# A change to a kernel

A Trainium2 kernel in raw Bass. Each change is traced through the code before it is run; then its result is given, and at the end why.

## The inputs

From the reference program:

~~~python
kernel_name = 'mk_early_fusion_d1_tok_img768_r4_32d4cd'
~~~

The reference program's inputs, by name, type and shape:

~~~text
x: float32 [8, 3, 64, 64]
txt: float32 [8, 128, 192]
L0_tok_W0: float32 [64, 48]
L0_tok_b0: float32 [64]
L0_tok_W1: float32 [64, 192]
L0_tok_b1: float32 [64]
L0_tok_W2: float32 [64, 768]
L0_tok_b2: float32 [64]
L0_tok_Wf: float32 [192, 192]
L0_tok_bf: float32 [192]
L0_tok_idx0: int32 [4096]
L0_tok_idx1: int32 [1024]
L0_tok_idx2: int32 [256]
L0_attn_w_qkv: float32 [12, 3, 192, 64]
L0_attn_w_o: float32 [768, 192]
L0_ffn_Wr: float32 [8, 192]
L0_ffn_Wi: float32 [8, 768, 192]
L0_ffn_bi: float32 [8, 768]
L0_ffn_Wo: float32 [8, 192, 768]
L0_ffn_bo: float32 [8, 192]
~~~

## The kernel

This version passes the check below. Parts that the changes do not touch are left out, as marked.

~~~python
from contextlib import ExitStack
import numpy as np
import concourse.bass as bass
from concourse import mybir
F32 = mybir.dt.float32
F32R = mybir.dt.float32r
I32 = mybir.dt.int32
U32 = mybir.dt.uint32
ALU = mybir.AluOpType
ACT = mybir.ActivationFunctionType
AX_X = mybir.AxisListType.X
# ... lines 12 to 17 stand in the diff
D = 192
KH = D // 2
MT = SEQ // P
NT = B * MT
NTOK = NT * P
HEADS, DH = 12, 64
NPAIR = HEADS // 2
DI = HEADS * DH
EMB = 64
E = 8
# ... lines 28 to 30 left out
REGION = NTOK + P
NBLK = 2 * NT + E
NBLK_LOADED = NBLK + 4
SPARE = NBLK_LOADED - 2 * NT
SLOTS = E * REGION + SPARE * P
ROW = D + 2
EPS = 1e-5
PRIMED = 1
class FillCount:
    def __init__(self, engine, free=None):
        self.engine, self.free = engine, free
        self.n, self.step_start, self.before, self.batch_first = [0, 0], [0, 0], None, None
    def enter_loop(self):
        self.before, self.n = self.n, [0, 0]
    def leave_loop(self):
        self.n = [self.before[j] + (B - 1) * self.n[j] for j in range(2)]
        self.before = None
    def count(self, j, b, n, per_batch):
        return n if self.before is None else (b - 1) * per_batch[j] + self.before[j] + n
    def done(self, j, b):
        return self.count(j, b, self.n[j], self.per_batch)
    def next(self, j, b):
        self.engine.wait_ge(self.free[j], self.done(j, b) + PRIMED)
        self.n[j] += 1
        return j
    def settled(self, b):
        for j in range(2):
            self.engine.wait_ge(self.free[j], self.done(j, b) + PRIMED)
    def settled_before_step(self, b):
        for j in range(2):
            self.engine.wait_ge(self.free[j], self.count(j, b, self.step_start[j], self.per_batch) + PRIMED)
    per_batch = (14, 13)
# ... lines 63 to 70 stand in the diff
    def sem(name):
        return ctx.enter_context(nc.semaphore(name))
    with ctx:
        h = sb(ctx, "h", [P, NT + MT, D])
        wi = sb(ctx, "wi", [KH + 1, 2, E * F])
        ident = sb(ctx, "ident", [P, P])
        tri = sb(ctx, "tri", [P, P])
        ones = sb(ctx, "ones", [P, P])
        wr = sb(ctx, "wr", [KH, 2, E])
        epsc = sb(ctx, "epsc", [P, 1])
        stats = sb(ctx, "stats", [P, NT + MT, 6])
        mv = sb(ctx, "mv", [P, NT + MT, 2])
        rstd = sb(ctx, "rstd", [P, NT + MT])
# ... lines 84 to 106 stand in the diff
        ya = sb(tk, "ya", [P, B * TOK_IMG])
# ... lines 108 to 128 stand in the diff
        pT = sb(at, "pT", [P, MT, SEQ])
# ... lines 130 to 162 stand in the diff
        bo_bc = sb(mo, "bo_bc", [P, E * D])
        xr = [sb(mo, f"xr{u}", [P, ROW]) for u in range(2)]
        dst = [sb(mo, f"dst{u}", [P, 2]) for u in range(2)]
        dst_next = [sb(mo, f"dst_next{u}", [P, 2]) for u in range(2)]
        xT = [sb(mo, f"xT{u}", [KH + 1, 2, P]) for u in range(2)]
        hs = sb(mo, "hs", [P, F])
        hT = sb(mo, "hT", [P, FT, P])
# ... lines 170 to 181 stand in the diff
        a_xn = sem("batch_normalised")
        x_full = [sem("projection0_ready"), sem("projection1_ready")]
        x_hi = [sem("projection0_high_part_ready"), sem("projection1_high_part_ready")]
        w_split, w_high = sem("attention_weights_split"), sem("attention_weights_high_parts")
        x_free = [sem("projection0_copied"), sem("projection1_copied")]
        s_full, s_max, exp_done = sem("scores_ready"), sem("max_ready"), [sem(f"exp_done{m}") for m in range(MT)]
        r_ready, p_ready, p_free = sem("sum_inverted"), sem("probs_ready"), [sem("probs0_used"), sem("probs1_used")]
        t_full, t_free = sem("probs_transposed"), [sem("transpose0_copied"), sem("transpose1_copied")]
        o_full, o_free = sem("head_pair_ready"), sem("head_pair_copied")
        h_done = sem("attention_added")
        r_ln, r_copy, r_gap, r_exp, r_masks, r_slot, r_free, r_end, r_blk = map(sem, (
            "router_input_ready", "routed_rows_copied", "logit_gap_ready", "gap_exp_ready", "choice_masks_ready",
            "slots_ready", "routed_rows_free", "pad_slots_ready", "block_experts_ready"))
        r_chain = sem("router_dve_step")
        s_scat, s_pads = sem("rows_scattered"), sem("padding_scattered")
        s_rconst, s_rpad = sem("router_constants_loaded"), sem("padding_rows_loaded")
        b_load = [sem("block_loaded0"), sem("block_loaded1")]
        b_x, b_xev, b_h, b_g, b_t, b_tev, b_y, b_yev, b_yw = map(sem, (
            "block_transposed", "block_transpose_copied", "hidden_ready", "gelu_done", "hidden_transposed",
            "hidden_transpose_copied", "expert_out_ready", "expert_bias_added", "expert_out_weighted"))
        b_addr, b_dst = sem("next_addresses_copied"), sem("addresses_ready")
        y_free = [sem("result0_free"), sem("result1_free")]
        b_scat = [sem("result_scattered0"), sem("result_scattered1")]
        z_load = [sem("results_loaded0"), sem("results_loaded1")]
        z_chain, z_sum, z_out = sem("first_result_added"), sem("output_tile_ready"), sem("output_stored")
        primed = [*x_free, *exp_done, *p_free, *t_free, o_free, r_free, b_xev, b_tev, b_yev, *y_free]
        block = ctx.enter_context(nc.Block())
        h_flat = h[:].rearrange("p t d -> p (t d)")
        def staged(kt, part):
            if kt == 0:
                return oT[0:KH, 2 * part:2 * part + 2, :].rearrange("p a b -> p (a b)")
# ... lines 213 to 223 stand in the diff
                sp.dma_start(dst_[:], src).then_inc(s_tokw, 16)
            sp.dma_start(wfa[:], WfT[0:P, :]).then_inc(s_tokw, 16)
            sp.dma_start(wfb[:], WfT[P:D, :]).then_inc(s_tokw, 16)
            sp.dma_start(bca[0:EMB, :], b0).then_inc(s_tokw, 16)
# ... lines 228 to 250 stand in the diff
            def first_slot(n):
                return sp.value_load(brow[0:1, bass.ds(n, 1)], min_val=0, max_val=SLOTS - P)
            for u in range(2):
                sp.dma_start(xr[u][:], xg[bass.ds(first_slot(u), P), :]).then_inc(b_load[u], 16)
            with sp.Fori(0, NBLK // 2) as i:
                for u in range(2):
# ... lines 257 to 259 left out
                    sp.dma_start(xr[u][:], xg[bass.ds(slot, P), :]).then_inc(b_load[u], 16)
# ... lines 261 to 264 left out
            for b in range(B):
# ... lines 266 to 268 left out
                for c in range(2):
                    src = z[c * NTOK + b * SEQ:c * NTOK + (b + 1) * SEQ, :].rearrange("(m p) d -> p m d", p=P)
                    sp.dma_start(zc[c][b % 2][:], src).then_inc(z_load[b % 2], 16)
# ... lines 272 to 277 left out
        @block.gpsimd
        def _(pool):
            for s in primed:
                pool.sem_inc(s, PRIMED)
# ... lines 282 to 299 stand in the diff
                    pool.memset(kz[i][0][s][DH:P, :].bitcast(F32), 0.0).then_inc(s_setup, 1)
                    pool.memset(kz[i][1][s][0:DH, :].bitcast(F32), 0.0).then_inc(s_setup, 1)
            def scatter_rows(r):
                pool.wait_ge(r_copy, r + 1)
                pool.wait_ge(r_slot, r + 1)
                pool.nop(nofuse=True)
                for c in range(2):
                    for m in range(MT):
                        pool.indirect_dma_start(out=xg, out_offset=bass.IndirectOffsetOnAxis(ap=sloti[:, c, m:m + 1], axis=0),
                                                in_=rows[c][:, m, :], in_offset=None).then_inc(s_scat, 16)
                pool.wait_ge(s_scat, 16 * 2 * MT * (r + 1) if isinstance(r, int) else r * (16 * 2 * MT) + 16 * 2 * MT)
                pool.sem_inc(r_free, 1)
# ... lines 312 to 322 stand in the diff
            with pool.Fori(0, NBLK // 2) as i:
                for u in range(2):
                    pool.wait_ge(b_yw, 2 * i + u + 1)
                    pool.nop(nofuse=True)
                    pool.indirect_dma_start(out=z, out_offset=bass.IndirectOffsetOnAxis(ap=dst[u][:, 0:1].bitcast(I32), axis=0),
                                            in_=yv[u][:], in_offset=None).then_inc(b_scat[u], 16)
                    pool.wait_ge(b_scat[u], 16 * (i + 1))
                    pool.sem_inc(y_free[u], 1)
# ... lines 331 to 383 stand in the diff
                last.then_inc(t_pe, 1)
                k += 1
            for b in range(0, B, 2):
                start_product(k)
                for j in range(2):
                    last = pe.matmul(bank[k % 4][0:EMB, j * TOK_IMG:(j + 1) * TOK_IMG],
# ... lines 390 to 399 stand in the diff
                    k += 1
            PB = [bank[0], bank[1]]
# ... lines 402 to 408 stand in the diff
            fills = FillCount(pe, x_free)
            def split_product(o, lhsT, rhs, kts):
                steps_ = [(kt, a, c) for kt in range(kts) for a, c in PARTS]
                for i, (kt, a, c) in enumerate(steps_):
                    last = pe.matmul(o, lhsT(kt, a), rhs(kt, c), start=i == 0, stop=i == len(steps_) - 1)
                return last
            def transpose_tokens(b, nth):
                pe.wait_ge(a_xn, nth + 1)
                for kt in range(2):
                    o = PB[fills.next(kt, b)]
                    for m in range(MT):
                        last = pe.transpose(o[0:KH, m * P:(m + 1) * P], xnb[:, m, kt * KH:(kt + 1) * KH], ident[:])
                    last.then_inc(x_full[kt], 1)
            def values(b, m, j):
                o = PB[fills.next(j, b)]
                c0 = 2 * DI + j * 384
                split_product(o[:, 0:384], lambda kt, a: xb[a][:, kt, m * P:(m + 1) * P],
                              lambda kt, c: wq[c][:, kt, c0:c0 + 384], 2).then_inc(x_full[j], 1)
# ... lines 427 to 455 left out
            def route_rank(b, r):
# ... lines 457 to 459 left out
                pe.matmul(o[:, E * MT:2 * E * MT], ones[:], msum[:], start=True, stop=True).then_inc(x_full[1], 1)
# ... lines 461 to 494 left out
            def batch(b, route):
                for n in range(HEADS):
# ... lines 497 to 506 left out
                    if n % 2 == 0:
                        pe.wait_ge(o_free, b * NPAIR + p + PRIMED)
# ... lines 509 to 522 left out
                pe.wait_ge(o_free, b * NPAIR + NPAIR + PRIMED)
# ... lines 524 to 555 left out
            pe.wait_ge(s_moew, 64)
            pe.wait_ge(s_setup, 13)
# ... lines 558 to 561 left out
            with pe.Fori(0, NBLK // 2) as i:
                ex = [expert_of_block(2 * i + u) for u in range(3)]
                for u in range(2):
                    n = 2 * i + u
                    for f in range(2):
                        pe.wait_ge(b_g, 2 * n + f + 1)
                        pe.wait_ge(b_tev, 2 * n + PRIMED)
                        for j in range(3):
                            last = pe.transpose(TT[f][:, j * P:(j + 1) * P], hs[:, (3 * f + j) * P:(3 * f + j + 1) * P], ident[:])
# ... lines 571 to 574 left out
                    for j in range(FT):
                        if j % 3 == 0:
                            pe.wait_ge(b_tev, 2 * n + j // 3 + 1 + PRIMED)
                        last = pe.matmul(YB[u][:, 0:D], hT[:, j, :], wo2[:, bass.ds(ex[u] * FT + j, 1), :].rearrange("p o d -> p (o d)"),
# ... lines 579 to 581 left out
        def _(act):
            def tok_copy(k, out_, in_, bias=None):
                act.wait_ge(t_pe, k + 1)
                act.wait_ge(t_ev, k)
                if bias is None:
# ... lines 587 to 624 stand in the diff
                seen.n[j] += 1
            def tokens(b):
                for kt in range(2):
                    full(kt, b)
                    act.activation(xb[0][:, kt, :], bank[kt][0:KH, 0:SEQ], ACT.Copy).then_inc(x_hi[kt], 1)
            def values(b, m, j):
                if j == 0:
                    full(0, b)
                    act.activation(v[:, m, 0:384], bank[0][:, 0:384], ACT.Copy).then_inc(x_free[0], 1)
                else:
                    seen.n[1] += 1
            def projected(b, p, j):
                full(j, b)
                if j == 0:
                    act.activation(qT[p % 2][0][:], bank[0][:, 0:SEQ], ACT.Copy, scale=DH ** -0.5).then_inc(x_hi[0], 1)
                else:
                    act.activation(kz[p % 2][0][0][0:DH, :], bank[1][0:DH, 0:SEQ], ACT.Copy)
                    act.activation(kz[p % 2][1][0][DH:P, :], bank[1][DH:P, 0:SEQ], ACT.Copy).then_inc(x_hi[1], 1)
            def logits_copied(b):
                full(0, b)
                act.activation(logits[:].rearrange("p t e -> p (t e)"), bank[0][:, 0:MT * E], ACT.Copy).then_inc(x_free[0], 1)
            def ranks_copied(b):
                full(1, b)
                act.activation(rank[:].rearrange("p a n -> p (a n)"), bank[1][:, 0:2 * E * MT], ACT.Copy).then_inc(x_free[1], 1)
            def route_transposed(b, kt):
                full(kt, b)
                act.activation(xt[:, kt, :], bank[kt][0:KH, 0:SEQ], ACT.Copy).then_inc(x_free[kt], 1)
# ... lines 652 to 685 left out
            def copy_rows(r):
                act.wait_ge(r_ln, r + 1)
                act.activation(rows[1][:, :, 0:D], rows[0][:, :, 0:D], ACT.Copy).then_inc(r_copy, 1)
            def gap_exp(r):
                act.wait_ge(r_gap, r + 1)
                act.activation(wts[:, 1, :], wts[:, 0, :], ACT.Exp).then_inc(r_exp, 1)
            def batch(b, route):
                for n in range(HEADS):
                    act.wait_ge(p_free[(n + 1) % 2], b * (HEADS // 2) + (n + 1) // 2 + PRIMED)
                    for j in range(2):
                        e = n * MT + j
                        act.wait_ge(t_full, b * HEADS * MT + e + 1)
                        act.activation(pT[:, j, :], bank[5 + e % 2][:, 0:SEQ], ACT.Copy).then_inc(t_free[e % 2], 1)
# ... lines 699 to 725 left out
            with act.Fori(0, NBLK // 2) as i:
                for u in range(2):
                    for f in range(2):
                        act.wait_ge(b_h, 4 * i + 2 * u + f + 3)
# ... lines 730 to 769 stand in the diff
                dve.wait_ge(x_hi[j], highs.done(j, b) + 1)
                highs.n[j] += 1
                seen.n[j] += 1
            def full(j, b):
                dve.wait_ge(x_full[j], seen.done(j, b) + 1)
                seen.n[j] += 1
            def normalised(nth):
                for m in range(MT):
                    t = nth * MT + m
                    last = dve.tensor_scalar(xnb[:, m, :], h_flat[:, bass.ds(t * D, D)], mv[:, bass.ds(t, 1), 0:1].rearrange("p o d -> p (o d)"),
                                             rstd[:, bass.ds(t, 1)], ALU.subtract, ALU.mult)
                last.then_inc(a_xn, 1)
            def tokens(b):
                for kt in range(2):
                    high(kt, b)
                    dve.tensor_tensor(xb[1][:, kt, :], bank[kt][0:KH, 0:SEQ], xb[0][:, kt, :].bitcast(F32), ALU.subtract).then_inc(x_free[kt], 1)
# ... lines 786 to 802 left out
            def step(instruction, r, last=False):
                steps[0] += 1
                instruction.then_inc(r_chain, 1)
                dve.wait_ge(r_chain, r * STEPS + steps[0])
            v_, y, q = (rs[:, i, :] for i in range(3))
            def route_norm(b, r):
                steps[0] = 0
                for j in range(2):
                    dve.wait_ge(x_free[j], seen.done(j, b) + PRIMED)
# ... lines 812 to 837 left out
            def route_choose(b, r):
                seen.n[0] += 1
                dve.wait_ge(x_free[0], seen.done(0, b) + PRIMED)
# ... lines 841 to 848 left out
            def route_masks(r):
                dve.tensor_tensor(wts[:, 0, :], mx8[:, :, 1], mx8[:, :, 0], ALU.subtract).then_inc(r_gap, 1)
# ... lines 851 to 856 left out
                dve.tensor_tensor(msum[:], m01[:, 0].rearrange("p e t -> p (e t)"), m01[:, 1].rearrange("p e t -> p (e t)"), ALU.add).then_inc(r_masks, 1)
# ... lines 858 to 865 left out
            def route_slots(b, r):
                seen.n[1] += 1
                dve.wait_ge(x_free[1], seen.done(1, b) + PRIMED)
# ... lines 869 to 881 left out
                dve.tensor_copy(sloti[:], slotf[:]).then_inc(r_slot, 1)
# ... lines 883 to 915 left out
            def row_max(b, n, m):
                dve.wait_ge(s_full, b * HEADS * MT + n * MT + m + 1)
                dve.tensor_reduce(nmax[:, n % 2, m:m + 1], bank[2 + m][:, 0:SEQ], AX_X, ALU.max, negate=True).then_inc(s_max, 1)
            def pair_copied(b, p):
                dve.wait_ge(o_full, b * NPAIR + p + 1)
                dve.tensor_copy(oT[:, p, :], bank[7][:, 0:SEQ]).then_inc(o_free, 1)
            def normalise(b, n):
                for m in range(MT):
                    dve.wait_ge(exp_done[m], b * HEADS + n + 1 + PRIMED)
                dve.reciprocal(rinv[:, n % 2, :], rsum[:, n % 2, :]).then_inc(r_ready, 1)
# ... lines 926 to 935 left out
            projected(0, 0, 1)
            projected(0, 1, 0)
            projected(0, 1, 1)
# ... lines 939 to 945 stand in the diff
                    for m in range(MT):
                        row_max(b, n + 1, m)
                    if n % 2 == 0 and n > 0:
# ... lines 949 to 955 left out
                    dve.tensor_copy(pT[:, 2, :], bank[5 + e % 2][:, 0:SEQ]).then_inc(t_free[e % 2], 1)
# ... lines 957 to 959 left out
                pair_copied(b, NPAIR - 1)
# ... lines 961 to 965 left out
                for m in range(MT):
                    full(m % 2, b)
                    t = b * MT + m
                    dst_ = h_flat[:, bass.ds(t * D, D)]
                    dve.tensor_tensor(dst_, dst_, bank[m % 2][:, 0:D], ALU.add).then_inc(x_free[m % 2], 1)
# ... lines 971 to 983 left out
            dve.engine_nop().then_inc(h_done, B * MT)
# ... lines 985 to 988 left out
            route_rows(r)
            seen.n = [seen.n[j] + 1 for j in range(2)]
            route_choose(B, r)
# ... lines 992 to 1000 stand in the diff
            step(dve.tensor_copy(nbf[:], nbi[:]), r)
            step(dve.tensor_tensor_scan(binc[:], ones[:, 0:E], nbf[:], 0.0, ALU.mult, ALU.add), r)
            step(dve.tensor_tensor(bcmp[:], binc[0:1, :].rearrange("p (o e) -> p o e", o=1).broadcast_to([1, NBLK_LOADED, E]), bn[:], ALU.is_le), r)
            step(dve.tensor_reduce(bexf[:], bcmp[:], AX_X, ALU.add), r)
            step(dve.tensor_scalar(bexf[:], bexf[:], float(E - 1), None, ALU.min), r)
            step(dve.tensor_copy(bex[:], bexf[:]), r)
            step(dve.tensor_scalar(nbf[:], nbf[:], -float(P), float(REGION), ALU.mult, ALU.add), r)
            step(dve.tensor_tensor(bcmp[:], bcmp[:], nbf[0:1, :].rearrange("p (o e) -> p o e", o=1).broadcast_to([1, NBLK_LOADED, E]), ALU.mult), r)
            step(dve.tensor_reduce(bexf[:], bcmp[:], AX_X, ALU.add), r)
            step(dve.tensor_scalar(bn[:, :, 0], bn[:, :, 0], float(P), None, ALU.mult), r)
            step(dve.tensor_tensor(bexf[:], bexf[:], bn[:, :, 0], ALU.add), r)
            step(dve.tensor_copy(brow[:], bexf[:]), r)
            dve.engine_nop().then_inc(r_blk, 1)
            def block_copy(u, it):
                dve.wait_ge(b_x, 2 * it + u + 1)
                dve.tensor_copy(xT[u][0:KH, :, :], bank[6][0:KH, 0:2 * P].rearrange("p (k n) -> p k n", k=2)).then_inc(b_xev, 1)
            def address_copy(u, it):
                dve.wait_ge(b_load[u], 16 * (it + 1))
                dve.tensor_copy(dst_next[u][:].bitcast(I32), xr[u][:, D:ROW].bitcast(I32)).then_inc(b_addr, 1)
            dve.wait_ge(s_moew, 64)
# ... lines 1021 to 1023 left out
            with dve.Fori(0, NBLK // 2) as i:
                ex = [dve.value_load(bex[0:1, bass.ds(2 * i + u, 1)], min_val=0, max_val=E - 1) for u in range(2)]
                for u in range(2):
# ... lines 1027 to 1032 left out
                    dve.tensor_copy(dst[u][:].bitcast(I32), dst_next[u][:].bitcast(I32)).then_inc(b_dst, 1)
                    dve.wait_ge(b_y, 2 * i + u + 1)
                    dve.tensor_tensor(yv[u][:], bank[4 + u][:, 0:D], bo_bc[:, bass.ds(ex[u] * D, D)], ALU.add).then_inc(b_yev, 1)
# ... lines 1036 to 1039 left out
            for b in range(B):
                dve.wait_ge(z_load[b % 2], 32 * (b // 2 + 1))
                hb = h[:, b * MT:(b + 1) * MT, :]
                dve.tensor_tensor(hb, hb, zc[0][b % 2][:], ALU.add).then_inc(z_chain, 1)
                dve.wait_ge(z_chain, b + 1)
                dve.tensor_tensor(hb, hb, zc[1][b % 2][:], ALU.add).then_inc(z_sum, 1)
def interpolation(n_in, n_out):
    pos = (np.arange(n_out, dtype=np.float32) + np.float32(0.5)) * np.float32(n_in / n_out) - np.float32(0.5)
    pos = np.clip(pos, 0.0, n_in - 1).astype(np.float32)
    lo = np.floor(pos).astype(np.int64)
    hi = np.minimum(lo + 1, n_in - 1)
    w = (pos - lo).astype(np.float32)
    m = np.zeros((n_in, n_out), np.float32)
    m[lo, np.arange(n_out)] += np.float32(1.0) - w
    m[hi, np.arange(n_out)] += w
    return m
def shape_constants():
    a1 = interpolation(64, TOK_IMG)
    a2 = interpolation(16, TOK_IMG)
    big = np.zeros((P, B, TOK_IMG), np.float32)
    for b in range(B):
        big[16 * b:16 * b + 16, b] = a2
    p = np.arange(P)
    dest = np.stack([c * NTOK + np.arange(NT)[None, :] * P + p[:, None] for c in range(2)], 1).astype(np.int32)
    pads = np.zeros((P, E, ROW), np.float32)
    pads[:, :, D] = (2 * NTOK + np.arange(E)[None, :] * P + p[:, None]).astype(np.int32).view(np.float32)
# ... lines 1066 to 1072 stand in the diff
        "expert_of": np.broadcast_to(np.arange(E, dtype=np.float32)[None, :, None], (P, E, MT)).copy(),
        "keep": np.broadcast_to((np.arange(E * MT) % MT != 0).astype(np.float32), (P, E * MT)).copy(),
# ... lines 1075 to 1081 stand in the diff
def kernel(x, txt, L0_tok_W0, L0_tok_b0, L0_tok_W1, L0_tok_b1, L0_tok_W2, L0_tok_b2, L0_tok_Wf, L0_tok_bf,
           L0_tok_idx0, L0_tok_idx1, L0_tok_idx2, L0_attn_w_qkv, L0_attn_w_o, L0_ffn_Wr, L0_ffn_Wi, L0_ffn_bi,
           L0_ffn_Wo, L0_ffn_bo):
    import concourse.bacc as bacc
    from concourse.bass_utils import run_bass_kernel_spmd
    x = np.asarray(x)
    def patches(p):
        n = IMG // p
        return x.reshape(B, CH, n, p, n, p).transpose(2, 4, 0, 3, 5, 1)
    def halves(w):
        return w.reshape(2, KH, -1).transpose(1, 0, 2)
    a = np.asarray
# ... lines 1094 to 1100 stand in the diff
        "W2T": a(L0_tok_W2).T.reshape(8, 96, EMB).transpose(1, 0, 2), "b2": a(L0_tok_b2).reshape(-1, 1),
        "WfT": a(L0_tok_Wf).T, "bf": a(L0_tok_bf).reshape(1, -1),
        "idx0": a(L0_tok_idx0), "idx1": a(L0_tok_idx1), "idx2": a(L0_tok_idx2),
        "wqkv": halves(a(L0_attn_w_qkv).transpose(2, 1, 0, 3).reshape(D, 3 * DI)),
        "wo": a(L0_attn_w_o).reshape(NPAIR, P, D).transpose(1, 0, 2),
        "WrT": halves(a(L0_ffn_Wr).T),
        "WiT": halves(a(L0_ffn_Wi).transpose(2, 0, 1).reshape(D, E * F)),
        "bi": a(L0_ffn_bi).reshape(1, -1),
        "WoT": a(L0_ffn_Wo).transpose(0, 2, 1).reshape(E * FT, P, D).transpose(1, 0, 2),
        "bo": a(L0_ffn_bo).reshape(1, -1),
# ... lines 1111 to 1114 left out
    for name, value in arrays.items():
        value = np.ascontiguousarray(value)
        given["in_" + name] = value
        aps[name] = nc.dram_tensor("in_" + name, value.shape, mybir.dt.from_np(value.dtype), kind="ExternalInput").ap()
    aps["xg"] = nc.dram_tensor("routed_rows", (SLOTS, ROW), F32, kind="Internal").ap()
    aps["z"] = nc.dram_tensor("routed_results", (2 * NTOK + (E + SPARE) * P, D), F32, kind="Internal").ap()
    aps["out"] = nc.dram_tensor("out_0", (B, SEQ, D), F32, kind="ExternalOutput").ap()
# ... lines 1122 to 1124 left out
~~~

## The check

Each version is built for the chip and then run in the instruction-level simulator with its race detector on. The run must end, and the outputs must be finite and agree with the reference within bounds. A version can fail by a data race, a semaphore race, a deadlock, NaN or inf, wrong values, a read of memory that it has not written, or a refusal by the build. The simulator fills memory that was never written with NaN and refuses most reads of bytes that still belong to an earlier tile. The race detector takes semaphore waits and drains, with what follows from them, as order. Queue order serves between TensorE's matmuls and transposes, except in the row-tile case below; on another engine it does not order a compute instruction's write after an earlier compute instruction's read, whatever the distance. It also counts as data races, when nothing orders them, two engines on one PSUM bank and 32-partition quadrant, reads included; two matmuls from different row tiles of one tiling mode into one bank and quadrant; and two Pool instructions in which different Q7 cores both read or both write the same 16 partitions, the cores being counted from each operand's start partition. A wait on an engine's compute instruction covers its earlier compute instructions. Most reads of SBUF or PSUM bytes last written under another tensor's name are refused, padding included.

## Change 1, to the kernel above

~~~diff
--- before.py
+++ after.py
@@ -12,6 +12,7 @@
 P = 128
 B = 8
 IMG, CH, GP = 64, 3, 16
+G1, G2 = 8, 2
 TOK_IMG = IMG * IMG // GP
 TOK_TXT = 128
 SEQ = TOK_IMG + TOK_TXT
@@ -63,8 +64,8 @@
 class SplitCount(FillCount):
     per_batch = (7, 7)
 def fused_layer_kernel(nc, xp0, xp1, xp2, txt, W0T, b0, W1T, b1, W2T, b2, WfT, bf, idx0, idx1, idx2,
-                       wqkv, wo, WrT, WiT, bi, WoT, bo, base2, ident_c, tri_c, A1, A2, expert_of, keep,
-                       region_c, place_c, block_no, dest_c, pad_rows, spare_rows, xg, z, out):
+                       wqkv, wo, WrT, WiT, bi, WoT, bo, ident_c, tri_c, A1, A2, expert_of, keep,
+                       region_c, block_no, dest_c, pad_rows, spare_rows, xg, z, out):
     ctx = ExitStack()
     def sb(stack, name, shape, dt=F32):
         return stack.enter_context(nc.sbuf_tensor(name, shape, dt))
@@ -84,23 +85,22 @@
         dest = sb(ctx, "dest", [P, 2, NT], I32)
         eo = sb(ctx, "eo", [P, E, MT])
         kp = sb(ctx, "kp", [P, E * MT])
-        place = sb(ctx, "place", [P, 1])
         nxt = sb(ctx, "nxt", [P, E])
         bn = sb(ctx, "bn", [1, NBLK_LOADED, E])
         bex = sb(ctx, "bex", [1, NBLK_LOADED], I32)
         brow = sb(ctx, "brow", [1, NBLK_LOADED], I32)
         tk = ExitStack()
         i0 = sb(tk, "i0", [P, 2, GP], I32)
-        i1 = sb(tk, "i1", [64, GP], I32)
-        i2 = sb(tk, "i2", [P, GP], I32)
-        i2b = sb(tk, "i2b", [P, GP], I32)
+        i1 = sb(tk, "i1", [P, G1], I32)
+        i2 = sb(tk, "i2", [P, G2], I32)
         g0 = sb(tk, "g0", [P, 2, GP, B * 3])
-        g1 = sb(tk, "g1", [64, GP, B * 12])
-        g2 = sb(tk, "g2", [P, GP, 48])
+        g1 = sb(tk, "g1", [P, G1, B * 12])
+        g2 = sb(tk, "g2", [P, G2, B * 48])
         g0b = sb(tk, "g0b", [P, 2, B, GP * 3])
-        g1b = sb(tk, "g1b", [64, B, GP * 12])
-        g0t = sb(tk, "g0t", [48, B * TOK_IMG])
-        g1t = sb(tk, "g1t", [96, 2, 512])
+        g1b = sb(tk, "g1b", [P, B, G1 * 12])
+        g2b = sb(tk, "g2b", [P, B, G2 * 48])
+        g0t = sb(tk, "g0t", [48, B * P])
+        g1t = sb(tk, "g1t", [96, B, P])
         g2t = sb(tk, "g2t", [96, 8, P])
         e1 = sb(tk, "e1", [64, 512])
         e2 = sb(tk, "e2", [P, EMB])
@@ -108,21 +108,36 @@
         yb = sb(tk, "yb", [EMB, B * TOK_IMG])
         a1 = sb(tk, "a1", [64, TOK_IMG])
         a2 = sb(tk, "a2", [P, B, TOK_IMG])
-        w0 = sb(tk, "w0", [48, EMB])
-        w1 = sb(tk, "w1", [96, 2, EMB])
-        w2 = sb(tk, "w2", [96, 8, EMB])
-        wfa = sb(tk, "wfa", [P, D])
-        wfb = sb(tk, "wfb", [EMB, D])
-        bca = sb(tk, "bca", [P, 1])
-        bcb = sb(tk, "bcb", [EMB, 1])
-        bf_bc = sb(tk, "bf_bc", [P, D])
         tk.close()
+        ro = ExitStack()
+        rows = [sb(ro, f"rows{c}", [P, MT, ROW]) for c in range(2)]
+        xt = sb(ro, "xt", [KH, 2, SEQ])
+        mv2 = sb(ro, "mv2", [P, MT, 2])
+        rs = sb(ro, "rs", [P, 3, MT])
+        rsi = sb(ro, "rsi", [P, MT], I32)
+        logits = sb(ro, "logits", [P, MT, E])
+        mx8 = sb(ro, "mx8", [P, MT, 8])
+        ix8 = sb(ro, "ix8", [P, MT, 8], U32)
+        ixf = sb(ro, "ixf", [P, 2, MT])
+        m01 = sb(ro, "m01", [P, 2, E, MT])
+        msum = sb(ro, "msum", [P, E * MT])
+        rank = sb(ro, "rank", [P, 2, E * MT])
+        inc = sb(ro, "inc", [P, E * MT])
+        slotf = sb(ro, "slotf", [P, 2, MT])
+        sloti = sb(ro, "sloti", [P, 2, MT], I32)
+        wts = sb(ro, "wts", [P, 2, MT])
+        tmp = sb(ro, "tmp", [P, 2, E * MT])
+        base = sb(ro, "base", [P, E])
+        nbi = sb(ro, "nbi", [P, E], I32)
+        nbf = sb(ro, "nbf", [P, E])
+        binc = sb(ro, "binc", [P, E])
+        ends = sb(ro, "ends", [1, E], I32)
+        pads = sb(ro, "pads", [P, E, ROW])
+        bcmp = sb(ro, "bcmp", [1, NBLK_LOADED, E])
+        bexf = sb(ro, "bexf", [1, NBLK_LOADED])
         at = ExitStack()
-        wq = [sb(at, f"wq{s}", [KH, 2, 3 * DI], F32R) for s in range(2)]
-        wot = sb(at, "wot", [P, NPAIR, D])
         xnb = sb(at, "xnb", [P, MT, D])
         xb = [sb(at, f"xb{s}", [KH, 2, SEQ], F32R) for s in range(2)]
-        v = sb(at, "v", [P, MT, DI])
         qT = [[sb(at, f"qT{i}{s}", [P, SEQ], F32R) for s in range(2)] for i in range(2)]
         kz = [[[sb(at, f"kz{i}{j}{s}", [P, SEQ], F32R) for s in range(2)] for j in range(2)] for i in range(2)]
         pr = [sb(at, f"pr{i}", [P, MT, SEQ]) for i in range(2)]
@@ -130,33 +145,18 @@
         nmax = sb(at, "nmax", [P, 2, MT])
         rsum = sb(at, "rsum", [P, 2, MT])
         rinv = sb(at, "rinv", [P, 2, MT])
+        wot = sb(at, "wot", [P, NPAIR, D])
+        wq = [sb(at, f"wq{s}", [KH, 2, 3 * DI], F32R) for s in range(2)]
+        v = sb(at, "v", [P, MT, DI])
         oT = sb(at, "oT", [P, NPAIR, SEQ])
-        rows = [sb(at, f"rows{c}", [P, MT, ROW]) for c in range(2)]
-        xt = sb(at, "xt", [KH, 2, SEQ])
-        mv2 = sb(at, "mv2", [P, MT, 2])
-        rs = sb(at, "rs", [P, 3, MT])
-        rsi = sb(at, "rsi", [P, MT], I32)
-        logits = sb(at, "logits", [P, MT, E])
-        mx8 = sb(at, "mx8", [P, MT, 8])
-        ix8 = sb(at, "ix8", [P, MT, 8], U32)
-        ixf = sb(at, "ixf", [P, 2, MT])
-        m01 = sb(at, "m01", [P, 2, E, MT])
-        msum = sb(at, "msum", [P, E * MT])
-        rank = sb(at, "rank", [P, 2, E * MT])
-        inc = sb(at, "inc", [P, E * MT])
-        slotf = sb(at, "slotf", [P, 2, MT])
-        sloti = sb(at, "sloti", [P, 2, MT], I32)
-        wts = sb(at, "wts", [P, 2, MT])
-        tmp = sb(at, "tmp", [P, 2, E * MT])
-        base = sb(at, "base", [P, E])
-        nbi = sb(at, "nbi", [P, E], I32)
-        nbf = sb(at, "nbf", [P, E])
-        binc = sb(at, "binc", [P, E])
-        padf = sb(at, "padf", [P, E])
-        padi = sb(at, "padi", [P, E], I32)
-        pads = sb(at, "pads", [P, E, ROW])
-        bcmp = sb(at, "bcmp", [1, NBLK_LOADED, E])
-        bexf = sb(at, "bexf", [1, NBLK_LOADED])
+        w0 = sb(at, "w0", [48, EMB])
+        w1 = sb(at, "w1", [96, 2, EMB])
+        w2 = sb(at, "w2", [96, 8, EMB])
+        wfa = sb(at, "wfa", [P, D])
+        wfb = sb(at, "wfb", [EMB, D])
+        bca = sb(at, "bca", [P, 1])
+        bcb = sb(at, "bcb", [EMB, 1])
+        bf_bc = sb(at, "bf_bc", [P, D])
         at.close()
         mo = ExitStack()
         wo2 = sb(mo, "wo2", [P, E * FT, D])
@@ -170,12 +170,16 @@
         yv = [sb(mo, f"yv{u}", [P, D]) for u in range(2)]
         zc = [[sb(mo, f"z{c}{u}", [P, MT, D]) for u in range(2)] for c in range(2)]
         mo.close()
+        ro.close()
         bank = [ctx.enter_context(nc.psum_tensor(f"bank{i}", [P, 512], F32)) for i in range(8)]
-        s_idx, s_const, s_g, s_i2, s_tokw, s_txt, s_moew = map(sem, (
-            "indices_loaded", "constants_loaded", "patches_gathered", "level2_index_ready",
+        s_idx, s_const, s_tokw, s_txt, s_moew = map(sem, (
+            "indices_loaded", "constants_loaded",
             "tokenizer_weights_loaded", "text_loaded", "expert_weights_loaded"))
         s_attw, s_xginit = sem("attention_weights_loaded"), sem("slots_initialised")
         s_setup = sem("constants_set")
+        s_g1, s_g2 = sem("patches1_gathered"), sem("patches2_gathered")
+        s_g0 = [sem("patches0_gathered0"), sem("patches0_gathered1")]
+        s_wot = sem("output_weights_loaded")
         t_grp = sem("patches_regrouped")
         t_pe, t_ev, t_h = sem("tokenizer_product_ready"), sem("tokenizer_product_copied"), sem("image_tokens_ready")
         ln_chain, ln_var, ln_std, ln_rstd = sem("ln_dve_step"), sem("variances_ready"), sem("std_ready"), sem("rstd_ready")
@@ -213,11 +217,11 @@
             return v[0:KH, part, :]
         @block.sync
         def _(sp):
+            for a in range(GP // G1):
+                sp.dma_start(i1[64 * a:64 * a + 64, :], idx1.rearrange("(t a j) -> a t j", j=G1, t=64)[a]).then_inc(s_idx, 16)
+            for a in range(GP // G2):
+                sp.dma_start(i2[16 * a:16 * a + 16, :], idx2.rearrange("(t a j) -> a t j", j=G2, t=16)[a]).then_inc(s_idx, 16)
             sp.dma_start(i0[:], idx0.rearrange("(a t i) -> t a i", a=2, i=GP)).then_inc(s_idx, 16)
-            sp.dma_start(i1[:], idx1.rearrange("(t i) -> t i", i=GP)).then_inc(s_idx, 16)
-            for b in range(B):
-                sp.dma_start(i2[16 * b:16 * b + 16, :], idx2.rearrange("(t i) -> t i", i=GP)).then_inc(s_idx, 16)
-            sp.dma_start(i2b[:], base2).then_inc(s_idx, 16)
             for dst_, src in ((ident, ident_c), (tri, tri_c), (wr, WrT)):
                 sp.dma_start(dst_[:], src).then_inc(s_const, 16)
             for dst_, src in ((w0, W0T), (w1, W1T), (w2, W2T), (a1, A1), (a2, A2)):
@@ -228,23 +232,28 @@
             sp.dma_start(bca[EMB:P, :], b1).then_inc(s_tokw, 16)
             sp.dma_start(bcb[:], b2).then_inc(s_tokw, 16)
             sp.dma_start(bf_bc[:], bf.broadcast_to([P, D])).then_inc(s_tokw, 16)
+            for kt in range(2):
+                for part in range(3):
+                    sp.dma_start(staged(kt, part), wqkv[:, kt, part * DI:(part + 1) * DI]).then_inc(s_attw, 16)
             for b in range(B):
                 sp.dma_start(h[:, b * MT + 2, :], txt[b]).then_inc(s_txt, 16)
             sp.dma_start(wi[0:KH, :, :], WiT).then_inc(s_moew, 16)
             sp.dma_start(wi[KH:KH + 1, 1, :], bi).then_inc(s_moew, 16)
-            for dst_, src in ((eo, expert_of), (kp, keep), (nxt, region_c), (place, place_c), (bn, block_no), (dest, dest_c)):
+            for dst_, src in ((eo, expert_of), (kp, keep), (nxt, region_c), (bn, block_no), (dest, dest_c)):
                 sp.dma_start(dst_[:], src).then_inc(s_rconst, 16)
             sp.dma_start(xg[E * REGION:SLOTS, :], spare_rows).then_inc(s_xginit, 16)
             sp.wait_ge(t_h, 16)
-            for kt in range(2):
-                for part in range(3):
-                    sp.dma_start(staged(kt, part), wqkv[:, kt, part * DI:(part + 1) * DI]).then_inc(s_attw, 16)
-            sp.dma_start(wot[:], wo).then_inc(s_attw, 16)
+            sp.dma_start(wot[:], wo).then_inc(s_wot, 16)
             sp.dma_start(pads[:], pad_rows).then_inc(s_rpad, 16)
             sp.wait_ge(h_done, B * MT)
             sp.dma_start(wo2[:], WoT).then_inc(s_moew, 16)
             sp.dma_start(bo_bc[:], bo.broadcast_to([P, E * D])).then_inc(s_moew, 16)
             sp.wait_ge(s_xginit, 16)
+            sp.wait_ge(s_rpad, 16)
+            sp.wait_ge(r_end, 1)
+            for e in range(E):
+                end = sp.value_load(ends[0:1, e:e + 1], min_val=0, max_val=SLOTS - P)
+                sp.dma_start(xg[bass.ds(end, P), :], pads[:, e, :]).then_inc(s_pads, 16)
             sp.wait_ge(s_scat, 16 * 2 * NT)
             sp.wait_ge(s_pads, 16 * E)
             sp.wait_ge(r_blk, 1)
@@ -282,18 +291,17 @@
             pool.memset(ones[:], 1.0).then_inc(s_setup, 1)
             pool.memset(epsc[:], EPS).then_inc(s_setup, 1)
             pool.memset(h[:, NT:NT + MT, :], 0.0).then_inc(s_setup, 1)
-            pool.wait_ge(s_idx, 16 * (B + 3))
-            pool.tensor_tensor(i2[:], i2[:], i2b[:], ALU.add).then_inc(s_i2, 1)
-            for i in range(GP):
-                for a in range(2):
+            pool.wait_ge(s_idx, 16 * (GP // G1 + GP // G2 + 1))
+            for j in range(G1):
+                pool.indirect_dma_start(out=g1[:, j, :], out_offset=None, in_=xp1,
+                                        in_offset=bass.IndirectOffsetOnAxis(ap=i1[:, j:j + 1], axis=0)).then_inc(s_g1, 16)
+            for j in range(G2):
+                pool.indirect_dma_start(out=g2[:, j, :], out_offset=None, in_=xp2,
+                                        in_offset=bass.IndirectOffsetOnAxis(ap=i2[:, j:j + 1], axis=0)).then_inc(s_g2, 16)
+            for a in range(2):
+                for i in range(GP):
                     pool.indirect_dma_start(out=g0[:, a, i, :], out_offset=None, in_=xp0,
-                                            in_offset=bass.IndirectOffsetOnAxis(ap=i0[:, a, i:i + 1], axis=0)).then_inc(s_g, 16)
-                pool.indirect_dma_start(out=g1[:, i, :], out_offset=None, in_=xp1,
-                                        in_offset=bass.IndirectOffsetOnAxis(ap=i1[:, i:i + 1], axis=0)).then_inc(s_g, 16)
-            pool.wait_ge(s_i2, 1)
-            for i in range(GP):
-                pool.indirect_dma_start(out=g2[:, i, :], out_offset=None, in_=xp2,
-                                        in_offset=bass.IndirectOffsetOnAxis(ap=i2[:, i:i + 1], axis=0)).then_inc(s_g, 16)
+                                            in_offset=bass.IndirectOffsetOnAxis(ap=i0[:, a, i:i + 1], axis=0)).then_inc(s_g0[a], 16)
             pool.wait_ge(t_h, 16)
             for i in range(2):
                 for s in range(2):
@@ -312,11 +320,6 @@
             with pool.Fori(1, B) as b:
                 scatter_rows(b - 1)
             scatter_rows(B - 1)
-            pool.wait_ge(s_rpad, 16)
-            pool.wait_ge(r_end, 1)
-            for e in range(E):
-                pool.indirect_dma_start(out=xg, out_offset=bass.IndirectOffsetOnAxis(ap=padi[:, e:e + 1], axis=0),
-                                        in_=pads[:, e, :], in_offset=None).then_inc(s_pads, 16)
             pool.wait_ge(h_done, B * MT)
             for u in range(2):
                 pool.memset(xT[u][KH:KH + 1, 1, :], 1.0).then_inc(s_setup, 1)
@@ -331,53 +334,33 @@
         @block.tensor
         def _(pe):
             pe.wait_ge(s_const, 48)
-            pe.wait_ge(s_g, 16 * 4 * GP)
-            pe.wait_ge(t_grp, 3)
             k = 0
-            def start_product(first):
-                if first >= 4:
-                    pe.wait_ge(t_ev, first - 3)
-            for b in range(0, B, 2):
-                start_product(k)
-                for j in range(4):
-                    last = pe.transpose(bank[k % 4][0:48, j * P:(j + 1) * P],
-                                        g0b[:, j % 2, b + j // 2, :], ident[:])
-                last.then_inc(t_pe, 1)
-                k += 1
-            for kt in range(2):
-                start_product(k)
-                for b in range(B):
-                    last = pe.transpose(bank[k % 4][0:96, b * 64:(b + 1) * 64],
-                                        g1b[:, b, kt * 96:(kt + 1) * 96], ident[0:64, 0:64])
-                last.then_inc(t_pe, 1)
-                k += 1
-            for kt in range(2):
-                start_product(k)
-                for j in range(4):
-                    last = pe.transpose(bank[k % 4][0:96, j * P:(j + 1) * P],
-                                        g2[:, (kt * 4 + j) * 2:(kt * 4 + j) * 2 + 2, :].rearrange("p i c -> p (i c)"), ident[:])
-                last.then_inc(t_pe, 1)
-                k += 1
+            def start_product(first, needs=0):
+                if max(first - 3, needs) > 0:
+                    pe.wait_ge(t_ev, max(first - 3, needs))
+            for level, src in ((1, g1b), (2, g2b)):
+                pe.wait_ge(t_grp, level)
+                for b in range(0, B, 4):
+                    start_product(k)
+                    for j in range(4):
+                        last = pe.transpose(bank[k % 4][0:96, j * P:(j + 1) * P], src[:, b + j, :], ident[:])
+                    last.then_inc(t_pe, 1)
+                    k += 1
             pe.wait_ge(s_tokw, 16 * 11)
-            pe.wait_ge(t_ev, 6)
+            start_product(k, 2)
             for b in range(B):
                 for kt in range(2):
-                    last = pe.matmul(bank[k % 4][0:64, b * 64:(b + 1) * 64], g1t[:, kt, b * 64:(b + 1) * 64], w1[:, kt, :],
+                    last = pe.matmul(bank[k % 4][0:64, b * 64:(b + 1) * 64], g1t[:, b, kt * 64:(kt + 1) * 64], w1[:, kt, :],
                                      start=kt == 0, stop=kt == 1)
             last.then_inc(t_pe, 1)
             k += 1
-            pe.wait_ge(t_ev, 8)
+            start_product(k, 4)
             for kt in range(8):
                 last = pe.matmul(bank[k % 4][:, 0:EMB], g2t[:, kt, :], w2[:, kt, :], start=kt == 0, stop=kt == 7)
             last.then_inc(t_pe, 1)
             k += 1
             for b in range(0, B, 2):
-                start_product(k)
-                pe.matmul(bank[k % 4][0:EMB, :], w0[:], g0t[:, b * TOK_IMG:(b + 2) * TOK_IMG],
-                          start=True, stop=True).then_inc(t_pe, 1)
-                k += 1
-            for b in range(0, B, 2):
-                start_product(k)
+                start_product(k, 5)
                 for j in range(2):
                     last = pe.matmul(bank[k % 4][EMB:P, j * TOK_IMG:(j + 1) * TOK_IMG],
                                      e1[:, (b + j) * 64:(b + j + 1) * 64], a1[:], start=True, stop=True)
@@ -390,10 +373,21 @@
                                      e2[:], a2[:, b + j, :], start=True, stop=True)
                 last.then_inc(t_pe, 1)
                 k += 1
-            pe.wait_ge(t_ev, 22)
-            for b in range(B):
-                for a in range(2):
+            for a in range(2):
+                pe.wait_ge(t_grp, 3 + a)
+                for b in range(0, B, 4):
                     start_product(k)
+                    for j in range(4):
+                        last = pe.transpose(bank[k % 4][0:48, j * P:(j + 1) * P], g0b[:, a, b + j, :], ident[:])
+                    last.then_inc(t_pe, 1)
+                    k += 1
+                for b in range(0, B, 4):
+                    start_product(k, k - 1)
+                    pe.matmul(bank[k % 4][0:EMB, :], w0[:], g0t[:, b * P:(b + 4) * P],
+                              start=True, stop=True).then_inc(t_pe, 1)
+                    k += 1
+                for b in range(B):
+                    start_product(k, k - b)
                     c0 = b * TOK_IMG + a * P
                     pe.matmul(bank[k % 4][:, 0:D], ya[:, c0:c0 + P], wfa[:], start=True, stop=False)
                     pe.matmul(bank[k % 4][:, 0:D], yb[:, c0:c0 + P], wfb[:], start=False, stop=True).then_inc(t_pe, 1)
@@ -402,7 +396,7 @@
             SB = bank[2:5]
             TB = bank[5:7]
             OB = bank[7]
-            pe.wait_ge(s_attw, 16 * 7)
+            pe.wait_ge(s_wot, 16)
             pe.wait_ge(w_split, 6)
             pe.wait_ge(s_setup, 11)
             PARTS = ((0, 0), (0, 1), (1, 0))
@@ -587,38 +581,42 @@
                     act.activation(out_, in_, ACT.Copy).then_inc(t_ev, 1)
                 else:
                     act.activation(out_, in_, ACT.Identity, bias=bias).then_inc(t_ev, 1)
+            for kt in range(2):
+                for part in range(3):
+                    if kt == part == 0:
+                        act.wait_ge(s_attw, 16 * 6)
+                    act.activation(wq[0][:, kt, part * DI:(part + 1) * DI], staged(kt, part), ACT.Copy).then_inc(w_high, 1)
             act.wait_ge(s_tokw, 16 * 11)
             k = 0
-            for j in range(4):
-                tok_copy(k, g0t[:, j * 512:(j + 1) * 512], bank[k % 4][0:48, :])
+            for half in range(2):
+                tok_copy(k, g1t[:, 4 * half:4 * half + 4, :].rearrange("p b t -> p (b t)"), bank[k % 4][0:96, :])
                 k += 1
-            for kt in range(2):
-                tok_copy(k, g1t[:, kt, :], bank[k % 4][0:96, :])
-                k += 1
-            for kt in range(2):
-                tok_copy(k, g2t[:, kt * 4:(kt + 1) * 4, :].rearrange("p a b -> p (a b)"), bank[k % 4][0:96, :])
+            for half in range(2):
+                tok_copy(k, g2t[:, :, 64 * half:64 * half + 64].rearrange("p a (b t) -> p b a t", t=16),
+                         bank[k % 4][0:96, :].rearrange("p (b a t) -> p b a t", a=8, t=16))
                 k += 1
             tok_copy(k, e1[:], bank[k % 4][0:64, :])
             k += 1
             tok_copy(k, e2[:], bank[k % 4][:, 0:EMB])
             k += 1
             for j in range(4):
-                tok_copy(k, ya[0:EMB, j * 512:(j + 1) * 512], bank[k % 4][0:EMB, :], bca[0:EMB, :])
-                k += 1
-            for j in range(4):
                 tok_copy(k, ya[EMB:P, j * 512:(j + 1) * 512], bank[k % 4][EMB:P, :], bca[EMB:P, :])
                 k += 1
             for j in range(4):
                 tok_copy(k, yb[:, j * 512:(j + 1) * 512], bank[k % 4][0:EMB, :], bcb[:])
                 k += 1
+            for a in range(2):
+                for half in range(2):
+                    tok_copy(k, g0t[:, half * 512:(half + 1) * 512], bank[k % 4][0:48, :])
+                    k += 1
+                for half in range(2):
+                    tok_copy(k, ya[0:EMB, :].rearrange("p (b a t) -> p b a t", a=2, t=P)[:, 4 * half:4 * half + 4, a, :],
+                             bank[k % 4][0:EMB, :].rearrange("p (b t) -> p b t", t=P), bca[0:EMB, :])
+                    k += 1
+                k += B
             act.wait_ge(s_setup, 2)
             act.wait_ge(ln_var, 1)
             act.activation(rstd[:], mv[:, :, 1], ACT.Sqrt, bias=epsc[:]).then_inc(ln_std, 1)
-            for kt in range(2):
-                for part in range(3):
-                    if kt == part == 0:
-                        act.wait_ge(s_attw, 16 * 7)
-                    act.activation(wq[0][:, kt, part * DI:(part + 1) * DI], staged(kt, part), ACT.Copy).then_inc(w_high, 1)
             seen = FillCount(act)
             def full(j, b):
                 act.wait_ge(x_full[j], seen.done(j, b) + 1)
@@ -730,40 +728,46 @@
                         act.activation(hs[:, f * FH:(f + 1) * FH], bank[f][:, 0:FH], ACT.Gelu).then_inc(b_g, 1)
         @block.vector
         def _(dve):
-            dve.wait_ge(s_g, 16 * 4 * GP)
-            for a in range(2):
-                dve.tensor_copy(g0b[:, a].rearrange("p b (i c) -> p i b c", c=3),
-                                g0[:, a].rearrange("p i (b c) -> p i b c", c=3)).then_inc(t_grp, 1)
-            dve.tensor_copy(g1b[:].rearrange("p b (i c) -> p i b c", c=12),
-                            g1[:].rearrange("p i (b c) -> p i b c", c=12)).then_inc(t_grp, 1)
-            dve.wait_ge(s_tokw, 16 * 11)
-            k = 22
-            for b in range(B):
-                for a in range(2):
-                    dve.wait_ge(t_pe, k + 1)
-                    dve.tensor_tensor(h[:, b * MT + a, :], bank[k % 4][:, 0:D], bf_bc[:], ALU.add).then_inc(t_ev, 1)
-                    k += 1
-            dve.wait_ge(t_ev, 38)
-            dve.engine_nop().then_inc(t_h, 16)
-            def layer_stats(done):
-                for t in range(NT + MT):
-                    last = dve.bn_stats(stats[:, t, :], h[:, t, :])
-                last.then_inc(ln_chain, 1)
-                dve.wait_ge(ln_chain, done)
-                for t in range(NT + MT):
-                    last = dve.bn_aggr(mv[:, t, :], stats[:, t, :])
-                last.then_inc(ln_var, 1)
-                dve.wait_ge(ln_var, done)
-            dve.wait_ge(s_txt, 16 * B)
-            layer_stats(1)
-            dve.wait_ge(ln_std, 1)
-            dve.reciprocal(rstd[:], rstd[:]).then_inc(ln_rstd, 1)
-            dve.wait_ge(ln_rstd, 1)
             for kt in range(2):
                 for part in range(3):
                     dve.wait_ge(w_high, kt * 3 + part + 1)
                     cols = slice(part * DI, (part + 1) * DI)
                     dve.tensor_tensor(wq[1][:, kt, cols], staged(kt, part), wq[0][:, kt, cols].bitcast(F32), ALU.subtract).then_inc(w_split, 1)
+            dve.wait_ge(s_g1, 16 * G1)
+            dve.tensor_copy(g1b[:].rearrange("p b (i c) -> p i b c", c=12),
+                            g1[:].rearrange("p i (b c) -> p i b c", c=12)).then_inc(t_grp, 1)
+            dve.wait_ge(s_g2, 16 * G2)
+            dve.tensor_copy(g2b[:].rearrange("p b (i c) -> p i b c", c=48),
+                            g2[:].rearrange("p i (b c) -> p i b c", c=48)).then_inc(t_grp, 1)
+            def layer_stats(tiles):
+                for t in tiles:
+                    last = dve.bn_stats(stats[:, t, :], h[:, t, :])
+                return last
+            dve.wait_ge(s_txt, 16 * B)
+            dve.wait_ge(s_setup, 3)
+            layer_stats([b * MT + 2 for b in range(B)] + list(range(NT, NT + MT)))
+            dve.wait_ge(s_tokw, 16 * 11)
+            for a in range(2):
+                dve.wait_ge(s_g0[a], 16 * GP)
+                dve.tensor_copy(g0b[:, a].rearrange("p b (i c) -> p i b c", c=3),
+                                g0[:, a].rearrange("p i (b c) -> p i b c", c=3)).then_inc(t_grp, 1)
+                k = 14 + a * 12 + 4
+                for b in range(B):
+                    dve.wait_ge(t_pe, k + 1)
+                    dve.tensor_tensor(h[:, b * MT + a, :], bank[k % 4][:, 0:D], bf_bc[:], ALU.add).then_inc(t_ev, 1)
+                    k += 1
+                dve.wait_ge(t_ev, k)
+                if a == 1:
+                    dve.engine_nop().then_inc(t_h, 16)
+                last = layer_stats([b * MT + a for b in range(B)])
+            last.then_inc(ln_chain, 1)
+            dve.wait_ge(ln_chain, 1)
+            for t in range(NT + MT):
+                last = dve.bn_aggr(mv[:, t, :], stats[:, t, :])
+            last.then_inc(ln_var, 1)
+            dve.wait_ge(ln_std, 1)
+            dve.reciprocal(rstd[:], rstd[:]).then_inc(ln_rstd, 1)
+            dve.wait_ge(ln_rstd, 1)
             seen = FillCount(dve)
             highs = SplitCount(dve)
             def high(j, b):
@@ -939,7 +943,7 @@
             for m in range(MT):
                 row_max(0, 0, m)
             normalise(0, 0)
-            dve.wait_ge(s_rconst, 16 * 6)
+            dve.wait_ge(s_rconst, 16 * 5)
             def batch(b, route):
                 for n in range(HEADS):
                     p = n // 2
@@ -992,9 +996,8 @@
             route_masks(r)
             route_weights(r)
             route_slots(B, r)
-            last = dve.tensor_scalar(padf[:], nxt[:], place[:], None, ALU.add)
-            step(last, r)
-            dve.tensor_copy(padi[:], padf[:]).then_inc(r_end, 1)
+            step(dve.tensor_copy(ends[:], nxt[0:1, :]), r)
+            dve.engine_nop().then_inc(r_end, 1)
             step(dve.tensor_scalar(base[:], eo[:, :, 0], -float(REGION), float(P - 1), ALU.mult, ALU.add), r)
             step(dve.tensor_tensor(nbi[:], nxt[:], base[:], ALU.add), r)
             step(dve.tensor_scalar(nbi[:], nbi[:], 7, None, ALU.logical_shift_right), r)
@@ -1066,7 +1069,6 @@
     spare = np.zeros((SPARE * P, ROW), np.float32)
     spare[:, D] = (2 * NTOK + E * P + np.arange(SPARE * P)).astype(np.int32).view(np.float32)
     return {
-        "base2": np.repeat((256 * (p // 16)).astype(np.int32)[:, None], GP, 1),
         "ident_c": np.eye(P, dtype=np.float32),
         "tri_c": np.triu(np.ones((P, P), np.float32), 1),
         "A1": a1, "A2": big,
@@ -1075,7 +1077,6 @@
         "block_no": np.broadcast_to(np.arange(NBLK_LOADED, dtype=np.float32)[None, :, None], (1, NBLK_LOADED, E)).copy(),
         "dest_c": dest,
         "region_c": np.broadcast_to(REGION * np.arange(E, dtype=np.float32)[None, :], (P, E)).copy(),
-        "place_c": p.astype(np.float32)[:, None],
         "pad_rows": pads,
         "spare_rows": spare,
     }
@@ -1094,7 +1095,7 @@
     arrays = {
         "xp0": patches(1).reshape(4096, B * 3),
         "xp1": patches(2).reshape(1024, B * 12),
-        "xp2": patches(4).transpose(2, 0, 1, 3, 4, 5).reshape(B * 256, 48),
+        "xp2": patches(4).reshape(256, B * 48),
         "txt": a(txt),
         "W0T": a(L0_tok_W0).T, "b0": a(L0_tok_b0).reshape(-1, 1),
         "W1T": a(L0_tok_W1).T.reshape(2, 96, EMB).transpose(1, 0, 2), "b1": a(L0_tok_b1).reshape(-1, 1),
~~~

### Trace

1. Hunks in order.
 - Constants `G1, G2 = 8, 2`. Arguments `base2` and `place_c` dropped.
 - SBUF: `place`, `i2b`, `padf`, `padi` go. `i1`, `i2`, `g1`, `g2`, `g1b`, `g0t`, `g1t` change shape; `g2b` and `ends` are new. Tokenizer weights move to the end of `at`, router buffers to a new stack `ro` under `at` and `mo`, and `wq`, `v`, `oT` behind `wot`.
 - Semaphores: `s_g`, `s_i2` go; `s_g1`, `s_g2`, `s_g0[2]`, `s_wot` come.
 - SP: index loads, early `wqkv`, `wot` on `s_wot`, pad rows stored by SP.
 - Pool: gather order, pad scatter removed.
 - PE, ACT, DVE: tokenizer order, early weight split, early statistics.
 - `s_rconst` 6 to 5, `ends`, host layout of `xp2`.

2. Do the early `wqkv` and tokenizer weight loads land on live `tk` bytes? `tk`, per partition: indices 128+32+8; six patch buffers of 3072 = 18432; `g0t`, `g1t`, `g2t` 12288; `e1`+`e2` 2304; `ya`+`yb` 16384; `a1`+`a2` 9216. The total is 58632+160 = 58792.
 `ro`: `rows` 4656, `xt` 3072, `pads` 6208, `bcmp` 1920, `bexf` 240, the rest 1384, in all 17480. `at` before `wq`: 2304+6144+6144+12288+9216+4608+72+4608 = 45384. So `wq` starts at about 62864, above 58792, and `v`, `oT`, `w0` to `bf_bc` lie higher. `wot` spans about 58256 to 62864 and overlaps the tail of `a2`; its load follows `sp.wait_ge(t_h, 16)`.

3. Space: `at` ends near 62864+60424 = 123288. The persistent part is about 75 KB with F = 768, so roughly 198 KB against about 213 KB usable. That is not within 5 KiB.

4. Who else writes `tk` bytes before `t_h`? The `kz` memsets follow `pool.wait_ge(t_h, 16)`, and `pads` follows SP's wait. Attention PE work follows `s_wot`, hence `t_h`. `t_h` fires after `dve.wait_ge(t_ev, k)` with k = 38, which follows every PE product and every copy.

5. Load counts. `s_idx`: 2+8+1 = 11 loads, wait 16*(2+8+1). `s_tokw`: 5+2+2+1+1 = 11. `s_attw`: 6, waited by ACT at 16*6. `s_rconst`: `eo`, `kp`, `nxt`, `bn`, `dest` = 5. Gathers: 8, 2, and 16 per `s_g0[a]`. All waits are at the full count, which the Trainium skill requires of DMA semaphores. `s_setup` 3 is the three memsets; 3+8 gives 11.

6. Layout, level 1: `i1[64a+t, j]` = idx1[16t+8a+j]. Transposing `g1b[:, b]` (128 by 96) gives columns 64a+t, so `g1t[:, b, kt*64:...]` holds features 96kt to 96kt+95 of the 16*12, matching `W1T` reshaped (2, 96). Level 2: `i2[16a+t, j]`, j of 2, 96 features per a, a = 0..7. The copy rearranges b,a,t into `g2t[:, a, 16b+t]`, so the product's rows are 16b+t, as `a2` expects. `xp2` as (256, B*48) agrees with gather columns b*48+c.

7. Level 0: `g0t[:, b*128+t]`, product N = 512, one bank. The copy goes to `ya` viewed (b a t), slice `4*half..., a`, and the final product reads `c0 = b*TOK_IMG + a*P`. They agree.

8. Product numbers. PE: 0,1 level 1; 2,3 level 2; 4 `e1`; 5 `e2`; 6–9; 10–13; 14,15 transposes; 16,17 products; 18–25 finals; 26–37 the same for a = 1. ACT counts 0–17, then `k += B` to 26, then 26–29. DVE uses 14+12a+4 = 18 and 30. All agree.

9. Are the reads covered? k=4 waits `t_ev` 2 (`g1t`); k=5 waits 4; k=6 waits 5 (`e1`); k=10 waits 7, past `e2` at 6. k=16 waits 15, k=17 waits 16: each reads the half copied by 14 or 15. Finals wait at least 18 through `k - b`, covering 16 and 17. k=28 waits 27. Bank reuse: `first - 3` ensures copy k-4 is done, for instance k=26 waits 23, past copy 22 of bank 2. The new `max(first - 3, needs)` keeps this.

10. Can two engines' increments of `t_ev` race? DVE's first follows `t_pe` 19, issued after PE saw `t_ev` 18. ACT's copy 26 waits `t_ev` 26, and DVE at 30 follows PE's wait for 30. One total order. Rewriting `g0t` at copy 26 waits `t_pe` 27, after products 16 and 17 by PE order.

11. Cycle at the start? DVE waits `w_high`, ACT waits `s_attw`, and SP issues those loads before any wait. PE waits `t_grp` 1 and 2, which need only gathers, then 3 and 4 later. `s_txt` and `s_setup` 3 come from SP and Pool without needing DVE. No cycle.

12. Staged data: `oT` and `v` are read by ACT and DVE before `w_split` 6, and PE waits that before products that cause their rewriting. The write after read is ordered through PE.

13. Statistics: text and dummy tiles follow `s_txt` and `s_setup` 3; image tiles follow `t_ev` 26 and 38. One `ln_chain` covers earlier `bn_stats`. The removed `ln_var` wait on DVE is replaced by `ln_std`, which ACT raises after `ln_var`. `mv` is safe.

14. Pads on SP: `ends` is written in a `step`, then `engine_nop` raises `r_end`; SP waits it and `s_rpad`. Still one step, so the chain count is unchanged. Does the store race with last-batch scatters, now that Pool's `s_scat` wait no longer precedes it? Scattered slots lie below `nxt[e]`; pads occupy nxt[e] to nxt[e]+127, inside REGION = NTOK+128. The bytes are disjoint. The `spare_rows` store likewise runs beside scatters to other rows of `xg`. Loads wait `s_scat` and `s_pads`.

15. `mo` now sits on `xnb`, `xb`, `qT`, `kz`, `pr`, `pT`, `nmax`, `rsum`, `rinv`, `wot` and part of `wq`, written after `h_done`. The last route after `h_done` uses only `ro`, which `mo` does not cover. Real-batch readers precede the final output product and so `h_done`. Whether dummy-batch work on `pr` or `kz` can outlast `h_done` depends on lines left out; printed chains (`s_full`, `exp_done`) make DVE wait for such work.

16. Weighing: no printed line shows a fault. The riskiest new access is SP's early write to `oT`, `v` and ACT's to `wq` while the tokenizer runs, closed by about 62864 above 58792. What remains is `wo2` over `pr`, unseen in part. The forecast is a pass.

Verdict before the run: it passes the check (chance of passing: 77 in 100).

### Result

The version passed the check.

## Why change 1 passed

A near version failed with a semaphore race:

~~~text
SemaphoreRace: DVE (I-3167) increments semaphore 115:tokenizer_product_copied from 18 to 19 and is not ordered after PE (I-703)'s wait for it >= 18, which can be met by Activation (I-2541) (incremented it to 18) and also by this update: on hardware the wait may pass after either.
~~~

From that version to this one:

~~~diff
--- before.py
+++ after.py
@@ -388,5 +388,5 @@
                     k += 1
                 for b in range(B):
-                    start_product(k, k - b if b >= 4 else k - b - 1)
+                    start_product(k, k - b)
                     c0 = b * TOK_IMG + a * P
                     pe.matmul(bank[k % 4][:, 0:D], ya[:, c0:c0 + P], wfa[:], start=True, stop=False)
~~~

The place that could most easily break is `t_ev`, one counter incremented by both ACT and DVE.

In round a = 0, ACT's copies 16 and 17 raise it to 17 and 18. DVE's first increment follows `dve.wait_ge(t_pe, k + 1)` at k = 18, that is, PE's product 18. `start_product(k, k - b)` makes PE wait for 18 before that product, so DVE cannot add before ACT's eighteenth increment has been seen. A count of 18 then means all of ACT's copies 0 to 17.

The near version used `k - b - 1` for b below 4. Product 18 then waited only for 17, so DVE could increment while copy 17 was unfinished. At b = 3, k = 21, the wait is max(18, 17) = 18, which either engine could meet. It is the only printed PE wait for 18 on `t_ev` in that version, so it is the wait in the message, which names ACT's increment to 18 and DVE's from 18 to 19. At b = 4 the wait is 19: ACT's 17 plus two from DVE could meet it while the second half of `ya`, which that product reads, was still being written (not run on a chip).

The deciding rule, that a wait must not be satisfiable by an increment ordered neither after the wait nor after the increments it counts, is the check's and the message's. The same expression waits for 30 before product 30.

The trace in hindsight. The forecast was right. Step 10 decided it: DVE's first increment is "issued after PE saw `t_ev` 18"; step 9 gives the wait of 18 that the near version lowered to 17.

Step 11, `t_grp` 1 and 2 "need only gathers", is false: DVE raises them after six `w_high` waits, hence after ACT's six copies and the `s_attw` loads. There is still no cycle.

Step 15, the last route "uses only `ro`", is false: printed lines also use `nxt`, `eo`, `ones`, `bn`, `bex` and `brow`, all outside `mo`.

Step 15's doubt about `wo2` over attention buffers rested on left-out lines; step 14's slot bounds rested on unseen routing lines. The pass settles both for the simulator only.

To carry over. When two engines increment one semaphore and the products are renumbered, check that each engine's first increment in a round is ordered behind the other's last one, or behind each wait that it could otherwise help to meet, even where a smaller count would cover the data read.
